# A change to a kernel

A Trainium2 kernel in raw Bass. Each change is traced through the code before it is run; then its result is given, and at the end why.

## The inputs

The reference program's inputs, by name, type and shape:

~~~text
x: float32 [4, 256, 128]
ctx_512: float32 [4, 1601, 64]
L0_attn_Wq: float32 [128, 256]
L0_attn_Wk: float32 [128, 256]
L0_attn_Wv: float32 [128, 256]
L0_attn_Wo: float32 [256, 128]
L0_xattn_Wk: float32 [128, 128]
L0_xattn_bk: float32 [128]
L0_xattn_Wq: float32 [128, 128]
L0_xattn_bq: float32 [128]
L0_xattn_Wv: float32 [128, 128]
L0_xattn_bv: float32 [128]
L0_xattn_Wck: float32 [64, 128]
L0_xattn_bck: float32 [128]
L0_xattn_Wcq: float32 [128, 128]
L0_xattn_bcq: float32 [128]
L0_xattn_Wcv: float32 [64, 128]
L0_xattn_bcv: float32 [128]
L0_xattn_Wp: float32 [128, 128]
L0_xattn_bp: float32 [128]
L0_ffn_gate_W: float32 [8, 128]
L0_ffn_W_gate: float32 [8, 512, 128]
L0_ffn_W_up: float32 [8, 512, 128]
L0_ffn_W_down: float32 [8, 128, 512]
L1_attn_w_qkv: float32 [3072, 128]
L1_attn_w_fproj: float32 [64, 32]
L1_attn_b_fproj: float32 [64]
L1_attn_w_out: float32 [128, 1024]
L1_attn_b_out: float32 [128]
L1_xattn_ln1_g: float32 [128]
L1_xattn_ln1_b: float32 [128]
L1_xattn_ln2_g: float32 [128]
L1_xattn_ln2_b: float32 [128]
L1_xattn_a1_wq: float32 [16, 128, 32]
L1_xattn_a1_wk: float32 [16, 128, 32]
L1_xattn_a1_wv: float32 [16, 128, 32]
L1_xattn_a1_li1_w: float32 [512, 128]
L1_xattn_a1_li1_b: float32 [128]
L1_xattn_a1_lnx_g: float32 [128]
L1_xattn_a1_lnx_b: float32 [128]
L1_xattn_a1_lny_g: float32 [128]
L1_xattn_a1_lny_b: float32 [128]
L1_xattn_a1_ln3_g: float32 [128]
L1_xattn_a1_ln3_b: float32 [128]
L1_xattn_a1_li2_w: float32 [128, 512]
L1_xattn_a1_li2_b: float32 [512]
L1_xattn_a1_li3_w: float32 [512, 128]
L1_xattn_a1_li3_b: float32 [128]
L1_xattn_a2_wq: float32 [16, 128, 32]
L1_xattn_a2_wk: float32 [16, 64, 32]
L1_xattn_a2_wv: float32 [16, 64, 32]
L1_xattn_a2_li1_w: float32 [512, 128]
L1_xattn_a2_li1_b: float32 [128]
L1_xattn_a2_lnx_g: float32 [128]
L1_xattn_a2_lnx_b: float32 [128]
L1_xattn_a2_lny_g: float32 [64]
L1_xattn_a2_lny_b: float32 [64]
L1_xattn_a2_ln3_g: float32 [128]
L1_xattn_a2_ln3_b: float32 [128]
L1_xattn_a2_li2_w: float32 [128, 512]
L1_xattn_a2_li2_b: float32 [512]
L1_xattn_a2_li3_w: float32 [512, 128]
L1_xattn_a2_li3_b: float32 [128]
L1_ffn_centroids: float32 [8, 128]
L1_ffn_ln_g: float32 [8, 128]
L1_ffn_ln_b: float32 [8, 128]
L1_ffn_w1: float32 [8, 512, 128]
L1_ffn_b1: float32 [8, 512]
L1_ffn_w2: float32 [8, 128, 512]
L1_ffn_b2: float32 [8, 128]
~~~

## The kernel

This version passes the check below. Parts that the changes do not touch are left out, as marked.

~~~python
import itertools
from contextlib import ExitStack
import numpy as np
import concourse.bass as bass
from concourse import mybir
F32 = mybir.dt.float32
BF16 = mybir.dt.bfloat16
ALU = mybir.AluOpType
ACT = mybir.ActivationFunctionType
AX = mybir.AxisListType
P = 128
B = 4
N = 256
C = 128
CC = 64
T_CTX = 1601
KT_CTX = -(-T_CTX // P)
TAIL = T_CTX - (KT_CTX - 1) * P
NT = B * N // P
H = 16
BH = B * H
E = 8
F = 512
FB = F // P
# ... lines 25 to 28 left out
EXP_LN = "natural_log_exp_and_others"
# ... lines 30 to 37 left out
    def at(self, n):
        return n + self.base
    def passed(self, n):
        self.base += n
class K:
    def __init__(self):
        self.sems = {}
def columns(widths):
    at, n = {}, 0
    for name, w in widths:
        at[name] = (n, w)
# ... lines 49 to 53 left out
W1, W1_N = columns([("q", 1024), ("qr", 1024), ("k", 1024), ("kr", 1024), ("v", 1024), ("o", 1024),
                    ("cos", N), ("sin", N)])
WF, WF_N = columns([("fp", 128), ("fourier", N)])
# ... lines 57 to 74 left out
def stage_setup(nc, k, ctx, d):
    def sb(name, shape, dt=F32):
        return ctx.enter_context(nc.sbuf_tensor(name, shape, dt))
    k.ps = ctx.enter_context(nc.psum_tensor("ps", [P, 8, 512], F32))
    k.x = sb("x", [P, NT, C])
    k.xT = sb("xT", [P, NT * P])
    k.ident = sb("ident", [P, P])
    k.identb = sb("identb", [P, P], BF16)
# ... lines 83 to 85 left out
    k.ones = sb("ones", [P, P])
# ... lines 87 to 99 left out
        k.sems[name] = Sem(ctx, nc, name)
    sems = k.sems
    with nc.Block() as block:
        @block.sync
        def _(sp):
            for s in sems.values():
                sp.sem_inc(s.s, CREDIT)
            sp.dma_start(k.col[:, :], d["col"]).then_inc(sems["loaded"].s, 16)
            sp.dma_start(k.row[:, :], d["row"].broadcast_to([P, ROW_N])).then_inc(sems["loaded"].s, 16)
            sp.dma_start(k.x[:, :, :], d["x"].rearrange("(t p) c -> p t c", p=P)).then_inc(sems["loaded"].s, 16)
    with nc.Block() as block:
        @block.sync
        def _(sp):
            sp.wait_ge(sems["loaded"].s, sems["loaded"].at(48))
# ... lines 114 to 140 left out
def stage_norm(nc, k, src, dst, gain=None, shift=None):
    vec, act = k.sems["vec"], k.sems["act"]
# ... lines 143 to 168 left out
        def _(a):
            a.preload_act_table_set(EXP_LN)
            a.wait_ge(vec.s, vec.at(2))
            a.activation(k.ln_lg[:, :], k.ln_mv[:, :, 1], ACT.Ln, bias=k.eps[:, 0:1]).then_inc(act.s, 1)
            a.wait_ge(act.s, act.at(1))
            a.activation(k.ln_rs[:, :], k.ln_lg[:, :], ACT.Exp, scale=-0.5).then_inc(act.s, 1)
# ... lines 175 to 177 left out
    mm, read = k.sems["mm"], k.sems["read"]
    with nc.Block() as block:
        @block.tensor
        def _(pe):
            for t in range(NT):
                ins = pe.transpose(k.ps[:, t // 4, (t % 4) * P:(t % 4 + 1) * P], src[:, t, :], k.ident[:, :])
                if t % 4 == 3:
                    ins.then_inc(mm.s, 1)
# ... lines 186 to 201 left out
        def _(sp):
            for dst, src in moves:
                sp.dma_start(dst, src).then_inc(loaded.s, 16)
            sp.wait_ge(loaded.s, loaded.at(16 * len(moves)))
    loaded.passed(16 * len(moves))
class Scratch:
    def __init__(self, nc, name, D, T, which, exact=False, thin=False):
        self.D, self.T = D, T
# ... lines 210 to 214 left out
        shape = (3, BH * D, T) if thin else (self.passes, BH * D, self.spp, T)
# ... lines 216 to 232 left out
    def store(self, sp, sem, row0, tile, col0, width):
        if self.thin:
            sp.dma_start(self.ap[:, bass.ds(row0, P), col0:col0 + width].rearrange("a r t -> r a t"),
                         tile[:, :, :]).then_inc(sem.s, 16)
            return
        for ps, slot, n, part, rep in self.moves:
            i = tile[:, part:part + 1, :].broadcast_to([P, n, width]) if rep else tile[:, part:part + n, :]
            sp.dma_start(self.ap[ps, bass.ds(row0, P), slot:slot + n, col0:col0 + width], i).then_inc(sem.s, 16)
    def load_pairs(self, sp, sem, dst, s, G, low):
        R = self.R
        v = self.ap[0].rearrange("r s t -> (r s) t")[bass.ds(s * (G * R), G * R), :].rearrange(
            "(g two r) t -> two r g t", two=2, g=G // 2)
        for half in range(2):
# ... lines 246 to 248 left out
    def load(self, sp, sem, dst, s, G):
        D, R = self.D, self.R
# ... lines 251 to 257 left out
        for ps in range(self.passes):
# ... lines 259 to 262 left out
        self.D, self.T = D, T
# ... lines 264 to 267 left out
    def store(self, sp, sem, b, t0, n, tile):
        sp.dma_start(self.ap[bass.ds(b * self.NB, self.NB), t0:t0 + n, :].rearrange("k t c -> t k c"),
                     tile[0:n, :].rearrange("p (k c) -> p k c", c=P)).then_inc(sem.s, 16)
RING = 4
LAG = 2
def stage_project(nc, k, name, heads, values):
    mm, read, act, vec, pool = (k.sems[n] for n in ("mm", "read", "act", "vec", "pool"))
    wrote = [k.sems["wrote%d" % n] for n in range(RING)]
    vwrote = [k.sems["vwrote%d" % n] for n in range(RING)]
    units = [(item, c) for item in heads for c in range(2)]
    U = len(units)
    NV = NT if values else 0
    stored = [0] * RING
    before = []
# ... lines 282 to 284 left out
    if values:
        vsrc, vw, vbias, vals = values
        D, DP = vals.D, vals.DP
    with ExitStack() as ctx:
        full = ctx.enter_context(nc.sbuf_tensor(name + "_full", [P, RING, 512], F32))
# ... lines 290 to 296 left out
                    def _(v):
                        v.memset(vt[:, :, :], 1.0)
# ... lines 299 to 346 left out
            def _(g):
                for u in range(U):
                    g.wait_ge(vec.s, vec.at(firsts(u)))
                    g.tensor_tensor(rest[:, u % RING, :], full[:, u % RING, :], part[:, u % RING, 0, :],
                                    ALU.subtract).then_inc(pool.s, 1)
# ... lines 352 to 376 left out
def stage_attention(nc, k, name, T, scale, mask, qs, ks, vals, out):
# ... lines 378 to 383 left out
    NSH = 1 if fp32 else 2
# ... lines 385 to 388 left out
    NS = BH // G
# ... lines 390 to 407 left out
    PIECES = 2 if NSL == 2 else 4
    (scores, scores_read, negmax, shift_t, shift_in, st_ready, exp_done, probs_used, out_read,
     masked, vec, filled, divided, inverted) = (k.sems[n] for n in (
         "scores", "scores_read", "negmax", "shift_t", "shift_in", "st_ready", "exp_done", "probs_used",
         "out_read", "masked", "vec", "filled", "divided", "inverted"))
# ... lines 413 to 420 left out
    with ExitStack() as ctx:
        def sb(n, shape, dtype=F32):
            return ctx.enter_context(nc.sbuf_tensor(name + "_" + n, shape, dtype))
# ... lines 424 to 429 left out
        prob = sb("prob", [P, 2, 1024])
        pm = sb("pm", [P, 2, 2, G, P]) if mask == "after" else None
        mxp = sb("mxp", [P, 2 * G, 4]) if cross else None
        mx = sb("mx", [P, 2, 2 * G])
        negm = sb("negm", [P, 2, 2 * G, NSH], dt)
        sums = sb("sums", [P, 2, 2 * N])
# ... lines 436 to 449 left out
        with nc.Block() as block:
# ... lines 451 to 483 left out
            def _(pe):
                def score_slot(s, buf, j):
# ... lines 486 to 491 left out
                    qt, g0, ng, c = slots[j]
# ... lines 493 to 509 left out
                def shift_rows(s, buf):
# ... lines 511 to 542 left out
                def weigh(s, buf, grp, between=()):
# ... lines 544 to 551 left out
                    for kt in groups[grp]:
                        rows = tile_rows(kt)
                        last = kt == KT - 1
                        for ones in (False,) if folded else (False, True):
                            for g in range(G):
# ... lines 557 to 560 left out
                                if ones or mask != "after":
                                    ins = pe.matmul(o[:, q0:N], w, pr, start=(kt == 0 and not ones), stop=last,
                                                    skip_group_check=True)
# ... lines 564 to 566 left out
                                if kt == 1:
                                    ins = pe.matmul(o[:, 0:P], w, pr[:, 0:P], start=False, stop=last,
                                                    skip_group_check=True)
# ... lines 570 to 615 left out
            def _(v):
                def maxima(s, buf, between=None):
                    v.wait_ge(negmax.s, (s - 1) + negmax.base)
                    held = 0
                    for j, slot in enumerate(slots):
# ... lines 621 to 627 left out
                        qt, g0, ng, c = slot
# ... lines 629 to 638 left out
                    high = negm[:, buf % 2, :, 0]
# ... lines 640 to 652 left out
                def invert(s, buf, piece):
                    if piece == 0 and not folded:
                        v.wait_ge(out_read.s, (s + 1) + out_read.base)
                    w_ = N // PIECES
# ... lines 657 to 660 left out
                def both(s, buf, more=True):
# ... lines 662 to 683 left out
            def _(a):
                def shift(s, buf):
# ... lines 686 to 692 left out
                def step(s, buf, more=True):
                    for grp in range(NG):
# ... lines 695 to 698 left out
                        a.wait_ge(probs_used.s, (s * NG + (grp - 1)) + probs_used.base)
                        banks = k.ps[:, 2 + 2 * ring:4 + 2 * ring, :].rearrange("p a b -> p (a b)")
                        a.activation(prob[0:rows, ring, 0:n], banks[0:rows, 0:n], ACT.Exp,
                                     scale=scale).then_inc(exp_done.s, 1)
                        if grp == min(1, NG - 1) and more:
                            shift(s + 1, (buf + 1) % NBUF)
                    a.wait_ge(divided.s, (s - 1) + divided.base)
                    a.wait_ge(probs_used.s, (s + 1) * NG + probs_used.base)
                    n = N if folded else 2 * N
                    a.activation(sums[:, buf % 2, 0:n], k.ps[:, 6, 0:n], ACT.Copy).then_inc(out_read.s, 1)
# ... lines 709 to 713 left out
            def _(g_):
                if folded:
                    g_.memset(sums[:, :, 0:N], 0.0).then_inc(filled.s, 1)
                    g_.wait_ge(filled.s, filled.at(1))
                if RS > R:
                    for r in (32, 64):
                        g_.memset(qb[r:r + 32, :, :, :, :], 0.0).then_inc(filled.s, 1)
                if paired:
                    for r in (SR, 64 + SR):
                        g_.memset(qz[r:r + NSH, :, :, :], 0.0).then_inc(filled.s, 1)
                    g_.memset(ones_of_k(64 + SR), ONES).then_inc(filled.s, 1)
                if RS == R and not paired:
                    g_.memset(kb[SR:SR + NSH, :, 0, :, :] if fp32 else ones_of_k(SR), 1.0 if fp32 else ONES).then_inc(
                        filled.s, 1)
                g_.wait_ge(filled.s, filled.at(NF))
                def masks(s, buf):
                    keep = k.keep_kq[:, :].unsqueeze(1).broadcast_to([P, G, P])
                    for kt in range(2):
                        ring = (buf * NG + kt) % 2
                        g_.wait_ge(exp_done.s, (s * NG + (kt + 1)) + exp_done.base)
                        g_.wait_ge(probs_used.s, (s * NG + (kt - 1)) + probs_used.base)
                        i = prob[:, ring, :].rearrange("p (g n) -> p g n", g=G)
                        g_.tensor_tensor(pm[:, ring, kt, :, :], i[:, :, kt * P:(kt + 1) * P], keep,
                                         ALU.mult).then_inc(masked.s, 1)
                def divide(s, buf):
                    g_.wait_ge(inverted.s, (s + 1) + inverted.base)
                    g_.tensor_tensor(out[:, bass.ds(s * N, N)], sums[:, buf % 2, 0:N], sums[:, buf % 2, N:2 * N],
                                     ALU.mult).then_inc(divided.s, 1)
                def both(s, buf, more=True):
# ... lines 743 to 750 left out
    for s_, n_ in [(scores, NS * NSL + 3 * folded), (scores_read, NS * NSL + 3 * folded), (negmax, NS),
                   (shift_t, NS), (shift_in, NS), (st_ready, NS * NG), (exp_done, NS * NG),
                   (probs_used, NS * NG), (out_read, NS), (divided, NS), (inverted, NS),
                   (masked, NS * NG if mask == "after" else 0), (vec, VI * NS), (filled, NF), (vfilled, NVF)] \
            + [(o, NS // NBUF * 16 * NDMA) for o in ops] + [(o, NS // 2 * 16 * NVD) for o in arrived]:
        s_.passed(n_)
def stage_output(nc, k, terms, w, bias):
    mm2, vec = k.sems["mm2"], k.sems["vec"]
    nb = w.shape[1] // C
    with nc.Block() as block:
        @block.gpsimd
        def _(g):
            if bias is not None:
                g.tensor_tensor(k.x[:, :, :], k.x[:, :, :], bias.unsqueeze(1).broadcast_to([P, NT, C]),
                                ALU.add).then_inc(k.sems["pool"].s, 1)
        @block.tensor
        def _(pe):
            for t in range(NT):
                todo = [(o, j) for o in terms for j in range(nb)]
                for n, (o, j) in enumerate(todo):
                    c0 = ((t // 2) * nb + j) * N + (t % 2) * P
                    ins = pe.matmul(k.ps[:, t // 4, (t % 4) * P:(t % 4 + 1) * P], o[:, c0:c0 + P],
                                    w[:, j * C:(j + 1) * C], start=(n == 0), stop=(n == len(todo) - 1))
                if t % 4 == 3:
                    ins.then_inc(mm2.s, 1)
        @block.vector
        def _(v):
            if bias is not None:
                v.wait_ge(k.sems["pool"].s, k.sems["pool"].at(1))
            for half in range(2):
                v.wait_ge(mm2.s, mm2.at(half + 1))
                xs = k.x[:, half * 4:half * 4 + 4, :].rearrange("p t c -> p (t c)")
                v.tensor_tensor(xs, k.ps[:, half, :], xs, ALU.add).then_inc(vec.s, 1)
    mm2.passed(2)
# ... lines 785 to 802 stand in the diff
                pe.matmul(k.ps[:, 7, 0:N], sub(wf, WF, "fp", 32), sub(wf, WF, "fourier", 32),
                          start=True, stop=True).then_inc(mm.s, 1)
            @block.scalar
            def _(a):
                a.wait_ge(mm.s, mm.at(1))
                a.activation(fenc[:, :], k.ps[:, 7, 0:N], ACT.Identity,
# ... lines 809 to 879 stand in the diff
        self.max_at, self.made_at = {}, {}
        self.reads = []
        self.groups = groups
        for s in range(-2, groups):
            for p in range(STEPS):
                late = []
                if 0 <= s + 2 < groups and p < 4:
                    late.append(("key", s + 2, p))
                if 0 <= s + 1 < groups and 2 <= p < 6:
                    late.append(("value", s + 1, p - 2))
                if 0 <= s + 1 < groups and p == STEPS - 1:
                    late.append(("shift", s + 1, 0))
                m = [("max", s + 1, n) for n in range(*MAX_AT[p])] if 0 <= s + 1 < groups else []
                early, m = m[0:3], m[3:]
# ... lines 894 to 902 left out
        self.index = {slot: n for n, slot in enumerate(self.reads)}
# ... lines 904 to 911 left out
def stage_context_rows(nc, k, name, ctx_rows, gain, shift, cT):
    mm, read, act, vec, loaded = (k.sems[n] for n in ("mm", "read", "act", "vec", "loaded"))
    W = KT_CTX * P
    order = (0, 2, 1, 3)
    with ExitStack() as ctx:
        def sb(n, shape, dtype=F32):
            return ctx.enter_context(nc.sbuf_tensor(name + "_" + n, shape, dtype))
        rows = sb("rows", [P, B, KT_CTX, CC])
        square = sb("square", [P, 2, KT_CTX, CC])
        both = sb("both", [P, 2, KT_CTX, 2 * CC])
# ... lines 922 to 924 left out
            def _(g):
                g.memset(rows[:, :, KT_CTX - 1, :], 0.0)
        with nc.Block() as block:
            @block.sync
            def _(sp):
                for n, b in enumerate(order):
                    src = ctx_rows[b * T_CTX:(b + 1) * T_CTX, :]
                    sp.dma_start(rows[:, b, 0:KT_CTX - 1, :], src[0:T_CTX - TAIL, :].rearrange(
                        "(t p) c -> p t c", p=P)).then_inc(loaded.s, 16)
                    sp.dma_start(rows[0:TAIL, b, KT_CTX - 1, :], src[T_CTX - TAIL:T_CTX, :]).then_inc(loaded.s, 16)
                    sp.wait_ge(loaded.s, loaded.at(32 * (n + 1)))
            @block.vector
            def _(v):
                def over(a, b):
                    return a[:, b, :].unsqueeze(2).broadcast_to([P, KT_CTX, CC])
                for n, b in enumerate(order):
                    v.wait_ge(loaded.s, loaded.at(32 * (n + 1)))
                    v.tensor_reduce(total[:, b, :], rows[:, b, :, :], AX.X, ALU.add).then_inc(vec.s, 1)
                    v.wait_ge(vec.s, vec.at(6 * n + 1))
                    v.tensor_scalar(mean[:, b, :], total[:, b, :], 1.0 / CC, None, ALU.mult).then_inc(vec.s, 1)
                    v.wait_ge(vec.s, vec.at(6 * n + 2))
                    v.tensor_tensor(rows[:, b, :, :], rows[:, b, :, :], over(mean, b), ALU.subtract).then_inc(vec.s, 1)
                    v.wait_ge(act.s, act.at(3 * n + 1))
                    v.tensor_reduce(total[:, b, :], square[:, n % 2, :, :], AX.X, ALU.add).then_inc(vec.s, 1)
                    v.wait_ge(vec.s, vec.at(6 * n + 4))
                    v.tensor_scalar(var[:, b, :], total[:, b, :], 1.0 / CC, None, ALU.mult).then_inc(vec.s, 1)
                    v.wait_ge(act.s, act.at(3 * n + 3))
                    half = b // 2
                    v.tensor_tensor(both[:, b % 2, :, half * CC:(half + 1) * CC], rows[:, b, :, :], over(rs, b),
                                    ALU.mult).then_inc(vec.s, 1)
                for i in range(2):
                    for q in range(4):
                        w = 512 if q < 3 else P
                        v.wait_ge(mm.s, mm.at(4 * i + q + 1))
                        v.tensor_scalar(cT[:, i * W + q * 512:i * W + q * 512 + w], k.ps[:, 4 * i + q, 0:w], gain, shift,
                                        ALU.mult, ALU.add).then_inc(read.s, 1)
# ... lines 961 to 984 left out
def stage_queries(nc, k, srcT, w, full, high, low):
    mm, act, vec = (k.sems[n] for n in ("mm", "act", "vec"))
    units = [(j, c) for j in range(4) for c in range(2)]
    with nc.Block() as block:
        @block.tensor
        def _(pe):
            for u, (j, c) in enumerate(units):
                pe.matmul(k.ps[:, u, :], w[:, j * P:(j + 1) * P], srcT[:, c * 512:(c + 1) * 512],
                          start=True, stop=True).then_inc(mm.s, 1)
        @block.scalar
        def _(a):
            for u, (j, c) in enumerate(units):
                a.wait_ge(mm.s, mm.at(u + 1))
                a.activation(full[:, j, c * 512:(c + 1) * 512], k.ps[:, u, :], ACT.Copy).then_inc(act.s, 1)
        @block.vector
        def _(v):
            for u, (j, c) in enumerate(units):
                cols = slice(c * 512, (c + 1) * 512)
                v.wait_ge(act.s, act.at(u + 1))
                v.tensor_copy(high[:, j, cols], full[:, j, cols]).then_inc(vec.s, 1)
                v.wait_ge(vec.s, vec.at(2 * u + 1))
                v.tensor_tensor(low[:, j, cols], full[:, j, cols], high[:, j, cols], ALU.subtract).then_inc(vec.s, 1)
# ... lines 1007 to 1009 left out
def stage_cross(nc, k, name, scale, cT, wk, wv, q, qh, ql, out):
    NS = B * 4
    G = 4
# ... lines 1013 to 1015 left out
     split, vec, filled) = (k.sems[n] for n in (
         "scores", "scores_read", "shift_t", "shift_in", "negmax", "st_ready", "exp_done", "probs_used", "out_read",
         "act", "inverted", "divided", "pool", "vec", "filled"))
# ... lines 1019 to 1024 left out
    def half(s):
# ... lines 1026 to 1028 left out
    with ExitStack() as ctx:
        def sb(n, shape, dtype=F32):
            return ctx.enter_context(nc.sbuf_tensor(name + "_" + n, shape, dtype))
# ... lines 1032 to 1037 left out
        prob = sb("prob", [P, 2, G, 512])
        onesb = sb("onesb", [P, P], BF16)
        shiftT = sb("shiftT", [P, 2, N], BF16)
        negm = sb("negm", [P, 2, 2 * G, 32], BF16)
        mxp = sb("mxp", [P, 2 * G, 4])
        mx = sb("mx", [P, 2 * G])
        sums = sb("sums", [P, 2, 2 * N])
        inv = sb("inv", [P, 2, N])
        with nc.Block() as block:
            @block.gpsimd
            def _(g_):
                g_.memset(negm[:, :, :, :], 0.0)
                g_.memset(onesb[:, :], 1.0)
            @block.scalar
            def _(a):
                a.preload_act_table_set(EXP_LN)
        with nc.Block() as block:
            @block.tensor
            def _(pe):
# ... lines 1057 to 1064 left out
                def ring(slot):
# ... lines 1066 to 1069 left out
                    if kind == "max":
                        qt, g, c = n // 16, n // 4 % 4, n % 4
# ... lines 1072 to 1111 left out
                def weigh(s, p):
# ... lines 1113 to 1138 left out
            def _(v):
                for s in range(NS):
                    for n in range(32):
                        slot = ("max", s, n)
                        qt, g, c = n // 16, n // 4 % 4, n % 4
# ... lines 1144 to 1151 left out
                    high, low = negm[:, s % 2, :, 0], negm[:, s % 2, :, 1]
# ... lines 1153 to 1157 left out
            def _(a):
                def exponent(s, p):
# ... lines 1160 to 1165 left out
                    a.activation(prob[0:rows, n % 2, :, 0:w], k.ps[0:rows, 2:6, 0:w], ACT.Exp,
                                 scale=scale).then_inc(exp_done.s, 1)
# ... lines 1168 to 1211 left out
                def divide(s):
                    g_.wait_ge(inverted.s, inverted.at(s + 1))
                    g_.wait_ge(out_read.s, out_read.at(s + 1))
                    g_.tensor_tensor(out[:, s * N:(s + 1) * N], sums[:, s % 2, 0:N], inv[:, s % 2, :],
                                     ALU.mult).then_inc(divided.s, 1)
# ... lines 1217 to 1239 left out
    for s_, n_ in ((scores, 32 * NS), (scores_read, 32 * NS), (made, 9 * NS), (taken, 9 * NS), (negmax, NS),
                   (st_ready, STEPS * NS), (exp_done, STEPS * NS), (probs_used, STEPS * NS), (out_read, NS),
                   (logged, NS), (inverted, NS), (divided, NS), (split, 2 * NS), (vec, 2 * NS),
                   (ops[0], 8 * NDMA * NS), (ops[1], 8 * NDMA * NS)):
        s_.passed(n_)
def stage_context(nc, k, name, wk, wv, kbias, vbias, scratch, vals, cT, pitch):
    D, DP = vals.D, vals.DP
# ... lines 1247 to 1257 left out
    kmm, vmm, act, vec, pool, read = (k.sems[n] for n in ("mm", "mm2", "act", "vec", "pool", "read"))
    wrote = [k.sems["wrote%d" % n] for n in range(RING)]
    vwrote = [k.sems["vwrote%d" % n] for n in range(RING)]
    ND = 16 * scratch.stores
    with ExitStack() as ctx:
        def sb(n, shape, dtype=F32):
            return ctx.enter_context(nc.sbuf_tensor(name + "_" + n, shape, dtype))
        rest = sb("rest", [P, RING, 401])
        part = sb("part", [P, RING, 3, 401], BF16)
        vt = sb("vt", [P, RING, H * DP])
# ... lines 1268 to 1270 left out
                def _(v):
                    v.memset(vt[:, :, :], 1.0)
# ... lines 1273 to 1333 left out
            def _(g):
                for n in range(NK):
                    W = widths[keys[n][2]]
                    g.wait_ge(act.s, act.at(seconds(n, NK)))
                    g.tensor_tensor(part[:, n % RING, 2, 0:W], rest[:, n % RING, 0:W], part[:, n % RING, 1, 0:W],
                                    ALU.subtract).then_inc(pool.s, 1)
# ... lines 1340 to 1368 left out
    mm, vec = k.sems["mm"], k.sems["vec"]
    with nc.Block() as block:
        @block.tensor
        def _(pe):
            for t in range(NT):
                ins = pe.matmul(k.ps[:, 0, t * E:(t + 1) * E], k.xT[:, t * P:(t + 1) * P], w, start=True, stop=True)
            ins.then_inc(mm.s, 1)
        @block.vector
        def _(v):
            v.wait_ge(mm.s, mm.at(1))
            v.tensor_scalar(dst[:, :, :].rearrange("p t e -> p (t e)"), k.ps[:, 0, 0:NT * E], scale, None,
                            ALU.mult).then_inc(vec.s, 1)
    mm.passed(1)
    vec.passed(1)
def stage_sinkhorn(nc, k, la):
    mm, vec, act = k.sems["mm"], k.sems["vec"], k.sems["act"]
    REST = SINK_ITERS - 1
    with ExitStack() as ctx:
        def sb(n, shape):
            return ctx.enter_context(nc.sbuf_tensor("sink_" + n, shape, F32))
# ... lines 1389 to 1467 left out
def stage_top(nc, k, name, score, weight, top, gains=None):
    vec = k.sems["vec"]
    with ExitStack() as ctx:
        def sb(n, shape):
            return ctx.enter_context(nc.sbuf_tensor(name + "_" + n, shape, F32))
# ... lines 1473 to 1503 left out
def stage_experts(nc, k, name, srcT, w_in, w_down, weight, gated):
    mm, mm2, read, act, vec = (k.sems[n] for n in ("mm", "mm2", "read", "act", "vec"))
    weights = (k.sems["weights0"], k.sems["weights1"])
    nw = 2 if gated else 1
    U = 2 * FB
    with ExitStack() as ctx:
        def sb(n, shape, dtype=F32):
            return ctx.enter_context(nc.sbuf_tensor(name + "_" + n, shape, dtype))
# ... lines 1512 to 1611 left out
def stage_expert_bias(nc, k, weight, b2):
    mm, read = k.sems["mm"], k.sems["read"]
# ... lines 1614 to 1627 left out
            def _(v):
                v.wait_ge(mm.s, mm.at(1))
                v.tensor_copy(wT[:, :], k.ps[0:E, 0:2, :].rearrange("p a b -> p (a b)")).then_inc(read.s, 1)
                v.wait_ge(mm.s, mm.at(2))
                v.tensor_tensor(k.x[:, :, :].rearrange("p t c -> p (t c)"),
                                k.ps[:, 2:4, :].rearrange("p a b -> p (a b)"),
                                k.x[:, :, :].rearrange("p t c -> p (t c)"), ALU.add).then_inc(read.s, 1)
    mm.passed(2)
    read.passed(2)
def stage_mlp(nc, k, name, srcT, w2, b2, w3, bias):
    mm, mm2, act, vec = (k.sems[n] for n in ("mm", "mm2", "act", "vec"))
# ... lines 1639 to 1642 left out
            def _(g):
                g.tensor_tensor(k.x[:, :, :], k.x[:, :, :], bias.unsqueeze(1).broadcast_to([P, NT, C]), ALU.add)
            @block.tensor
            def _(pe):
                for u in range(2 * FB):
                    c, f = u // FB, u % FB
                    pe.wait_ge(act.s, act.at(u - 3))
                    pe.matmul(k.ps[:, u % 4, :], w2[:, f * P:(f + 1) * P], srcT[:, c * 512:(c + 1) * 512],
                              start=True, stop=True).then_inc(mm.s, 1)
            @block.scalar
            def _(a):
                for u in range(2 * FB):
                    c, f = u // FB, u % FB
                    a.wait_ge(mm.s, mm.at(u + 1))
                    a.activation(hid[:, f, c * 512:(c + 1) * 512], k.ps[:, u % 4, :], ACT.Gelu,
                                 bias=b2[:, f:f + 1]).then_inc(act.s, 1)
# ... lines 1659 to 1662 left out
            def _(pe):
                for t in range(NT):
                    for f in range(FB):
                        ins = pe.matmul(k.ps[:, t // 4, (t % 4) * P:(t % 4 + 1) * P], hid[:, f, t * P:(t + 1) * P],
                                        w3[:, f * C:(f + 1) * C], start=(f == 0), stop=(f == FB - 1))
                    if t % 4 == 3:
                        ins.then_inc(mm2.s, 1)
            @block.vector
            def _(v):
                for half in range(2):
                    v.wait_ge(mm2.s, mm2.at(half + 1))
                    xs = k.x[:, half * 4:half * 4 + 4, :].rearrange("p t c -> p (t c)")
                    v.tensor_tensor(xs, k.ps[:, half, :], xs, ALU.add).then_inc(vec.s, 1)
    mm2.passed(2)
    vec.passed(2)
def stage_add(nc, k, dst, a, b=None):
    with nc.Block() as block:
        @block.gpsimd
        def _(g):
            if b is None:
                g.tensor_copy(dst[:, :, :], a[:, :, :])
            else:
                g.tensor_tensor(dst[:, :, :], a[:, :, :], b[:, :, :], ALU.add)
def stage_sigmoid_of_best(nc, k, logits, best, weight):
    vec, act = k.sems["vec"], k.sems["act"]
    with nc.Block() as block:
        @block.vector
        def _(v):
            v.tensor_reduce(best[:, :], logits[:, :, :], AX.X, ALU.max).then_inc(vec.s, 1)
            v.wait_ge(act.s, act.at(1))
            v.tensor_scalar(best[:, :], best[:, :], 1.0, None, ALU.add).then_inc(vec.s, 1)
# ... lines 1694 to 1699 left out
        def _(a):
            a.wait_ge(vec.s, vec.at(1))
            a.activation(best[:, :], best[:, :], ACT.Exp, scale=-1.0).then_inc(act.s, 1)
    vec.passed(3)
    act.passed(1)
def decoder(nc, d, out):
    k = K()
    with ExitStack() as whole:
        def sb_in(ctx, name, shape, dtype=F32):
            return ctx.enter_context(nc.sbuf_tensor(name, shape, dtype))
# ... lines 1710 to 1715 left out
        with ExitStack() as ctx:
# ... lines 1717 to 1731 left out
            with ExitStack() as c2:
# ... lines 1733 to 1737 left out
                heads = [(k.xT, sub(w0, W0, "xq"), col("xq"), q1, 0),
                         (k.xT, sub(w0, W0, "xk"), col("xk"), k1, 0),
                         (k.xT, sub(w0, W0, "xcq"), col("xcq"), qc, 0)]
                stage_project(nc, k, "p1", heads, (k.xT, sub(w0, W0, "xv"), row("xv"), v1))
                with ExitStack() as c3:
                    cT0 = sb_in(c3, "cT0", [P, B * T_CTX])
# ... lines 1744 to 1746 left out
                stage_attention(nc, k, "a1", N, 8 ** -0.5, "causal", q1, k1, v1, o1)
                stage_attention(nc, k, "ac", T_CTX, 8 ** -0.5, None, qc, kc, vc, oc)
                stage_output(nc, k, [o1, oc], sub(w0, W0, "xp"), row("xp"))
            stage_norm(nc, k, k.x, k.x)
            stage_transpose(nc, k, k.x, [(k.xT, None, None)])
            with ExitStack() as c2:
                plan = sb_in(c2, "plan", [P, NT, E])
                kept = sb_in(c2, "kept", [P, NT, E])
                weight = sb_in(c2, "weight0", [P, NT, E])
                stage_logits(nc, k, sub(w0, W0, "gate"), plan, -1.0 / SINK_EPS)
                stage_sinkhorn(nc, k, plan)
                stage_add(nc, k, kept, plan)
                stage_top(nc, k, "top0", plan, weight, 2,
                          [kept[:, :, r:r + 1].broadcast_to([P, NT, E]) for r in range(2)])
                stage_experts(nc, k, "e0", k.xT, d["e0_in"], d["e0_down"], weight, True)
            stage_norm(nc, k, k.x, k.x)
        stage_transpose(nc, k, k.x, [(k.xT, None, None)])
        with ExitStack() as ctx:
# ... lines 1765 to 1775 stand in the diff
            wx = sb_in(ctx, "wx", [P, WX_N])
            wc1 = sb_in(ctx, "wc1", [P, WC1_N])
            xx = sb_in(ctx, "xx", [P, NT, C])
            keep = sb_in(ctx, "keep", [P, NT, C])
            z = sb_in(ctx, "z", [P, NT, C])
            yT = sb_in(ctx, "yT", [P, NT * P])
            cent = sb_in(ctx, "cent", [P, E])
            lny = COL["a2lny_g"][0]
            stage_load(nc, k, [(k.col[CC:P, lny:lny + 2], d["col"][0:CC, lny:lny + 2]), (cent[:, :], d["cent"]), (wc1[0:CC, :], d["wc1"]), (wc1[CC:P, :], d["wc1"])])
            stage_add(nc, k, xx, k.x)
            for unit in ("a1", "a2"):
                ln = "ln1" if unit == "a1" else "ln2"
                stage_load(nc, k, [(wx[:, :], d["w" + unit])])
                stage_norm(nc, k, k.x, k.x, row(ln + "_g"), row(ln + "_b"))
                stage_add(nc, k, keep, k.x)
                stage_norm(nc, k, k.x, z)
                with ExitStack() as c2:
                    oo = sb_in(c2, unit + "o", [P, BH // 4 * N])
                    if unit == "a1":
                        qs, ks = (Scratch(nc, unit + which, 32, N, which) for which in "qk")
                        vv = Values(nc, unit + "v", 32, N)
                        stage_transpose(nc, k, z, [(k.xT, col(unit + "lnx_g"), col(unit + "lnx_b")),
                                                   (yT, col(unit + "lny_g"), col(unit + "lny_b"))])
                        qa, ka = WX["q"][0], WX["k"][0]
                        heads = [(k.xT, wx[:, qa + j * P:qa + (j + 1) * P], None, qs, j * P) for j in range(4)]
                        heads += [(yT, wx[:, ka + j * P:ka + (j + 1) * P], None, ks, j * P) for j in range(4)]
                        stage_project(nc, k, "p" + unit, heads, (yT, sub(wx, WX, "v"), None, vv))
# ... lines 1803 to 1837 left out
            def _(sp):
                o = k.sems["out"]
                sp.dma_start(out.rearrange("(t p) c -> p t c", p=P), k.x[:, :, :]).then_inc(o.s, 16)
                sp.wait_ge(o.s, o.at(16))
def layout(i):
# ... lines 1843 to 1867 left out
    turn = np.concatenate([np.arange(1, hd, 2), np.arange(0, hd, 2)])
# ... lines 1869 to 1875 left out
    d["wf"] = pack(WF, WF_N, {"fp": np.tile(i["L1_attn_w_fproj"].T, (1, 2)), "fourier": fourier}, 32)
# ... lines 1877 to 1926 left out
~~~

## The check

Each version is built for the chip and then run in the instruction-level simulator with its race detector on. The run must end, and the outputs must be finite and agree with the reference within bounds. A version can fail by a data race, a semaphore race, a deadlock, NaN or inf, wrong values, a read of memory that it has not written, or a refusal by the build. The simulator fills memory that was never written with NaN and refuses most reads of bytes that still belong to an earlier tile.

## Change 1, to the kernel above

~~~diff
--- before.py
+++ after.py
@@ -785,18 +785,17 @@
     vec.passed(2)
     if bias is not None:
         k.sems["pool"].passed(1)
-def stage_project_rotary(nc, k, w1, wf, qs, ks, values):
-    mm, read, vec, pool, act = (k.sems[n] for n in ("mm", "read", "vec", "pool", "act"))
-    wrote = (k.sems["wrote0"], k.sems["wrote1"])
-    D = 64
+def stage_project_rotary(nc, k, w1, wf, q, kk, vv):
+    mm, mm2, act, vec, turn, pool = (k.sems[n] for n in ("mm", "mm2", "act", "vec", "read", "pool"))
     units = [(which, j, c) for which in "qk" for j in range(8) for c in range(2)]
     vunits = [(t, half) for t in range(NT) for half in range(2)]
-    vwrote = [k.sems["vwrote%d" % n] for n in range(RING)]
+    U, DEEP = len(units), 3
+    alone = [u % 3 == 2 for u in range(U)]
+    done_by_pool = [sum(1 + alone[i] for i in range(u + 1)) for u in range(U)]
+    done_by_vec = [sum(not alone[i] for i in range(u + 1)) for u in range(U)]
     with ExitStack() as ctx:
-        vt = ctx.enter_context(nc.sbuf_tensor("rot_vt", [P, RING, H * D], F32))
         fenc = ctx.enter_context(nc.sbuf_tensor("fenc", [P, N], F32))
-        turned = ctx.enter_context(nc.sbuf_tensor("turned", [P, 2, 2, 512], F32))
-        full = ctx.enter_context(nc.sbuf_tensor("rot_full", [P, 2, 512], F32))
+        turned = ctx.enter_context(nc.sbuf_tensor("turned", [P, DEEP, 2, 512], F32))
         with nc.Block() as block:
             @block.tensor
             def _(pe):
@@ -809,71 +808,231 @@
                              bias=sub(k.col, COL, "fp")).then_inc(act.s, 1)
         mm.passed(1)
         act.passed(1)
+        def place(u):
+            which, j, c = units[u]
+            o = (q if which == "q" else kk)[:, j, c * 512:(c + 1) * 512]
+            return o, o.rearrange("p (b n) -> p b n", b=2)
+        f3 = fenc[:, :].unsqueeze(1).broadcast_to([P, 2, N])
         with nc.Block() as block:
             @block.tensor
             def _(pe):
                 for u, (which, j, c) in enumerate(units):
-                    pe.wait_ge(vec.s, vec.at(2 * (u - 1)))
+                    if u > 1:
+                        pe.wait_ge(turn.s, turn.at(2 * (u - 1)))
                     for r, suffix in enumerate(("", "r")):
                         a0 = W1[which + suffix][0] + j * P
                         ins = pe.matmul(k.ps[:, (u % 2) * 2 + r, :], w1[:, a0:a0 + P],
                                         k.xT[:, c * 512:(c + 1) * 512], start=True, stop=True)
                     ins.then_inc(mm.s, 1)
-                for u, (t, half) in enumerate(vunits):
-                    pe.wait_ge(act.s, act.at(u - 3))
-                    a0 = W1["v"][0] + half * 512
-                    pe.matmul(k.ps[:, 4 + u % 4, :], k.xT[:, t * P:(t + 1) * P], w1[:, a0:a0 + 512],
-                              start=True, stop=True).then_inc(mm.s, 1)
+                    if u % 2 == 1:
+                        n = u // 2
+                        t, half = vunits[n]
+                        if n >= 4:
+                            pe.wait_ge(act.s, act.at(n - 3))
+                        a0 = W1["v"][0] + half * 512
+                        pe.matmul(k.ps[:, 4 + n % 4, :], k.xT[:, t * P:(t + 1) * P], w1[:, a0:a0 + 512],
+                                  start=True, stop=True).then_inc(mm2.s, 1)
             @block.vector
             def _(v):
-                for u, (which, j, c) in enumerate(units):
+                def join(u):
+                    if not alone[u]:
+                        v.wait_ge(pool.s, pool.at(done_by_pool[u]))
+                        o = place(u)[0]
+                        v.tensor_tensor(o, turned[:, u % DEEP, 0, :], turned[:, u % DEEP, 1, :],
+                                        ALU.add).then_inc(vec.s, 1)
+                for u in range(U):
                     v.wait_ge(mm.s, mm.at(u + 1))
-                    v.wait_ge(pool.s, pool.at(2 * (u - 1)))
+                    if u >= DEEP:
+                        v.wait_ge(pool.s, pool.at(done_by_pool[u - DEEP]))
+                        v.wait_ge(vec.s, vec.at(done_by_vec[u - DEEP]))
                     for r, table in enumerate(("cos", "sin")):
-                        v.tensor_tensor(turned[:, u % 2, r, :].rearrange("p (b n) -> p b n", b=2),
+                        v.tensor_tensor(turned[:, u % DEEP, r, :].rearrange("p (b n) -> p b n", b=2),
                                         k.ps[:, (u % 2) * 2 + r, :].rearrange("p (b n) -> p b n", b=2),
                                         sub(w1, W1, table).unsqueeze(1).broadcast_to([P, 2, N]),
-                                        ALU.mult).then_inc(vec.s, 1)
+                                        ALU.mult).then_inc(turn.s, 1)
+                    if u > 0:
+                        join(u - 1)
+                join(U - 1)
             @block.gpsimd
             def _(g):
-                for u, (which, j, c) in enumerate(units):
-                    g.wait_ge(vec.s, vec.at(2 * u + 2))
-                    g.wait_ge(wrote[u % 2].s, wrote[u % 2].at(16 * (u // 2)))
-                    g.tensor_tensor(full[:, u % 2, :], turned[:, u % 2, 0, :], turned[:, u % 2, 1, :],
-                                    ALU.add).then_inc(pool.s, 1)
-                    g.wait_ge(pool.s, pool.at(2 * u + 1))
-                    f3 = full[:, u % 2, :].rearrange("p (b n) -> p b n", b=2)
-                    g.tensor_tensor(f3, f3, fenc[:, :].unsqueeze(1).broadcast_to([P, 2, N]),
-                                    ALU.add).then_inc(pool.s, 1)
+                for u in range(U):
+                    g.wait_ge(turn.s, turn.at(2 * u + 1))
+                    t3 = turned[:, u % DEEP, 0, :].rearrange("p (b n) -> p b n", b=2)
+                    g.tensor_tensor(t3, t3, f3, ALU.add).then_inc(pool.s, 1)
+                    if alone[u]:
+                        g.wait_ge(turn.s, turn.at(2 * u + 2))
+                        g.wait_ge(pool.s, pool.at(done_by_pool[u] - 1))
+                        g.tensor_tensor(place(u)[0], turned[:, u % DEEP, 0, :], turned[:, u % DEEP, 1, :],
+                                        ALU.add).then_inc(pool.s, 1)
             @block.scalar
             def _(a):
-                for u, (t, half) in enumerate(vunits):
-                    a.wait_ge(mm.s, mm.at(len(units) + u + 1))
-                    a.wait_ge(vwrote[t % RING].s, vwrote[t % RING].at(16 * (t // RING)))
-                    a.activation(vt[:, t % RING, half * 512:(half + 1) * 512], k.ps[:, 4 + u % 4, :],
+                for n, (t, half) in enumerate(vunits):
+                    a.wait_ge(mm2.s, mm2.at(n + 1))
+                    a.activation(vv[:, t, half * 512:(half + 1) * 512], k.ps[:, 4 + n % 4, :],
                                  ACT.Copy).then_inc(act.s, 1)
-            @block.sync
-            def _(sp):
-                for u, (which, j, c) in enumerate(units):
-                    sp.wait_ge(pool.s, pool.at(2 * u + 2))
-                    dst = (qs if which == "q" else ks).ap[0].rearrange("(b r) s t -> r b (s t)", b=B)
-                    sp.dma_start(dst[j * P:(j + 1) * P, 2 * c:2 * c + 2, :],
-                                 full[:, u % 2, :].rearrange("p (b n) -> p b n", b=2)).then_inc(wrote[u % 2].s, 16)
-                for t in range(NT):
-                    sp.wait_ge(act.s, act.at(2 * t + 2))
-                    values.store(sp, vwrote[t % RING], t // 2, (t % 2) * P, P, vt[:, t % RING, :])
-                for n in range(2):
-                    sp.wait_ge(wrote[n].s, wrote[n].at(16 * len(units) // 2))
-                for n in range(RING):
-                    sp.wait_ge(vwrote[n].s, vwrote[n].at(16 * NT // RING))
-    mm.passed(len(units) + len(vunits))
-    vec.passed(2 * len(units))
-    pool.passed(2 * len(units))
+    mm.passed(U)
+    mm2.passed(len(vunits))
+    turn.passed(2 * U)
+    vec.passed(done_by_vec[-1])
+    pool.passed(done_by_pool[-1])
     act.passed(len(vunits))
-    for w_ in vwrote:
-        w_.passed(16 * NT // RING)
-    for n in range(2):
-        wrote[n].passed(16 * len(units) // 2)
+def stage_wide(nc, k, name, scale, q, kk, vv, out):
+    NS, D = B * 8, 64
+    (scores, scores_read, negmax, shift_t, shift_in, st_ready, exp_done, probs_used, sums_used, out_read, logged, inverted,
+     divided, added, vec) = (k.sems[n] for n in (
+         "scores", "scores_read", "negmax", "shift_t", "shift_in", "st_ready", "exp_done", "probs_used", "mm2", "out_read",
+         "act", "inverted", "divided", "pool", "vec"))
+    with ExitStack() as ctx:
+        def sb(n, shape, dtype=F32):
+            return ctx.enter_context(nc.sbuf_tensor(name + "_" + n, shape, dtype))
+        prob = sb("prob", [P, 3, 2, 2, N])
+        both = sb("both", [P, 2, 2, N])
+        onesb = sb("onesb", [P, P], BF16)
+        shiftT = sb("shiftT", [P, 2, N], BF16)
+        negm = sb("negm", [P, 2, 4, D], BF16)
+        mx = sb("mx", [P, 2, 4])
+        sums = sb("sums", [P, 2, 2 * N])
+        inv = sb("inv", [P, 2, N])
+        def head(h):
+            return slice(D * h, D * h + D)
+        def at(s):
+            return s // 8, s % 8
+        with nc.Block() as block:
+            @block.gpsimd
+            def _(g_):
+                g_.memset(negm[:, :, :, :], 0.0)
+            @block.vector
+            def _(v):
+                v.memset(onesb[:, :], 1.0)
+            @block.scalar
+            def _(a):
+                a.preload_act_table_set(EXP_LN)
+        with nc.Block() as block:
+            @block.tensor
+            def _(pe):
+                def plain_scores(s):
+                    b, j = at(s)
+                    if s > 0:
+                        pe.wait_ge(scores_read.s, scores_read.at(2 * s))
+                    for qt in range(2):
+                        for h in range(2):
+                            ins = pe.matmul(k.ps[:, h, qt * N:(qt + 1) * N], q[head(h), j, b * N + qt * P:b * N + (qt + 1) * P],
+                                            kk[head(h), j, b * N:(b + 1) * N], start=True, stop=True)
+                            if qt == 1:
+                                ins.then_inc(scores.s, 1)
+                def shift_rows(s):
+                    pe.wait_ge(negmax.s, negmax.at(s + 1))
+                    pe.wait_ge(shift_in.s, shift_in.at(s))
+                    for qt in range(2):
+                        for h in range(2):
+                            ins = pe.matmul(k.ps[head(h), 7, qt * P:(qt + 1) * P], negm[:, s % 2, 2 * h + qt, :],
+                                            k.identb[:, :], start=True, stop=True)
+                    ins.then_inc(shift_t.s, 1)
+                def transposed_scores(s):
+                    b, j = at(s)
+                    if s > 1:
+                        pe.wait_ge(exp_done.s, exp_done.at(s - 1))
+                    pe.wait_ge(shift_in.s, shift_in.at(s + 1))
+                    for t in range(2):
+                        for h in range(2):
+                            pe.matmul(k.ps[:, 2 + s % 2 * 2 + h, t * N:(t + 1) * N],
+                                      kk[head(h), j, b * N + t * P:b * N + (t + 1) * P], q[head(h), j, b * N:(b + 1) * N],
+                                      start=True, stop=False)
+                        for h in range(2):
+                            ins = pe.matmul(k.ps[:, 2 + s % 2 * 2 + h, t * N:(t + 1) * N], onesb[head(h), :],
+                                            shiftT[head(h), s % 2, :], start=False, stop=True)
+                    ins.then_inc(st_ready.s, 1)
+                def weigh(s):
+                    b, j = at(s)
+                    pe.wait_ge(exp_done.s, exp_done.at(s + 1))
+                    pe.wait_ge(out_read.s, out_read.at(s))
+                    for t in range(2):
+                        for h in range(2):
+                            ins = pe.matmul(k.ps[head(h), 6, 0:N], vv[:, 2 * b + t, j * P + h * D:j * P + (h + 1) * D],
+                                            prob[:, s % 3, h, t, :], start=(t == 0), stop=(t == 1), skip_group_check=True)
+                    ins.then_inc(probs_used.s, 1)
+                    pe.wait_ge(added.s, added.at(s + 1))
+                    for h in range(2):
+                        ins = pe.matmul(k.ps[head(h), 6, N:2 * N], k.ones[:, 0:D], both[:, s % 2, h, :],
+                                        start=False, stop=True, skip_group_check=True)
+                    ins.then_inc(sums_used.s, 1)
+                for s in range(-3, NS):
+                    if 0 <= s + 2 < NS:
+                        shift_rows(s + 2)
+                    if s + 3 < NS:
+                        plain_scores(s + 3)
+                    if s >= 0:
+                        weigh(s)
+                    if 0 <= s + 2 < NS:
+                        transposed_scores(s + 2)
+            @block.vector
+            def _(v):
+                for s in range(NS):
+                    for h in range(2):
+                        v.wait_ge(scores.s, scores.at(2 * s + h + 1))
+                        v.tensor_reduce(mx[:, s % 2, 2 * h:2 * h + 2], k.ps[:, h, :].rearrange("p (q n) -> p q n", q=2),
+                                        AX.X, ALU.max).then_inc(scores_read.s, 1)
+                    v.wait_ge(scores_read.s, scores_read.at(2 * s + 2))
+                    if s > 1:
+                        v.wait_ge(shift_t.s, shift_t.at(s - 1))
+                    high, low = negm[:, s % 2, :, 0], negm[:, s % 2, :, 1]
+                    v.tensor_scalar(high, mx[:, s % 2, :], -1.0, None, ALU.mult).then_inc(vec.s, 1)
+                    v.wait_ge(vec.s, vec.at(s + 1))
+                    v.scalar_tensor_tensor(out=low, in0=mx[:, s % 2, :], scalar=-1.0, in1=high,
+                                           op0=ALU.mult, op1=ALU.subtract).then_inc(negmax.s, 1)
+            @block.scalar
+            def _(a):
+                def exponent(s):
+                    a.wait_ge(st_ready.s, st_ready.at(s + 1))
+                    if s > 2:
+                        a.wait_ge(probs_used.s, probs_used.at(s - 2))
+                        a.wait_ge(added.s, added.at(s - 2))
+                    b0 = 2 + s % 2 * 2
+                    a.activation(prob[:, s % 3, :, :, :].rearrange("p h t n -> p (h t n)"),
+                                 k.ps[:, b0:b0 + 2, :].rearrange("p a b -> p (a b)"), ACT.Exp,
+                                 scale=scale).then_inc(exp_done.s, 1)
+                def shift(s):
+                    a.wait_ge(shift_t.s, shift_t.at(s + 1))
+                    if s > 1:
+                        a.wait_ge(st_ready.s, st_ready.at(s - 1))
+                    a.activation(shiftT[:, s % 2, :], k.ps[:, 7, 0:N], ACT.Copy).then_inc(shift_in.s, 1)
+                def results(s):
+                    a.wait_ge(sums_used.s, sums_used.at(s + 1))
+                    if s > 1:
+                        a.wait_ge(divided.s, divided.at(s - 1))
+                    a.activation(sums[:, s % 2, N:2 * N], k.ps[:, 6, N:2 * N], ACT.Ln).then_inc(logged.s, 1)
+                    a.activation(sums[:, s % 2, 0:N], k.ps[:, 6, 0:N], ACT.Copy).then_inc(out_read.s, 1)
+                    a.wait_ge(logged.s, logged.at(s + 1))
+                    a.activation(inv[:, s % 2, :], sums[:, s % 2, N:2 * N], ACT.Exp, scale=-1.0).then_inc(inverted.s, 1)
+                for s in range(-3, NS):
+                    if 0 <= s + 2 < NS:
+                        shift(s + 2)
+                    if s >= 0:
+                        results(s)
+                    if 0 <= s + 2 < NS:
+                        exponent(s + 2)
+            @block.gpsimd
+            def _(g_):
+                def add(s):
+                    g_.wait_ge(exp_done.s, exp_done.at(s + 1))
+                    if s > 1:
+                        g_.wait_ge(sums_used.s, sums_used.at(s - 1))
+                    g_.tensor_tensor(both[:, s % 2, :, :], prob[:, s % 3, :, 0, :], prob[:, s % 3, :, 1, :],
+                                     ALU.add).then_inc(added.s, 1)
+                def divide(s):
+                    g_.wait_ge(inverted.s, inverted.at(s + 1))
+                    g_.wait_ge(out_read.s, out_read.at(s + 1))
+                    g_.tensor_tensor(out[:, s * N:(s + 1) * N], sums[:, s % 2, 0:N], inv[:, s % 2, :],
+                                     ALU.mult).then_inc(divided.s, 1)
+                for s in range(NS):
+                    add(s)
+                    if s > 0:
+                        divide(s - 1)
+                divide(NS - 1)
+    for s_, n_ in ((scores, 2 * NS), (scores_read, 2 * NS), (negmax, NS), (shift_t, NS), (shift_in, NS), (st_ready, NS),
+                   (exp_done, NS), (probs_used, NS), (sums_used, NS), (out_read, NS), (logged, NS), (inverted, NS),
+                   (divided, NS), (added, NS), (vec, NS)):
+        s_.passed(n_)
 class Turns:
     def __init__(self, groups, tiles):
         self.slots = {}
@@ -1765,11 +1924,11 @@
             w1 = sb_in(ctx, "w1", [P, W1_N])
             wf = sb_in(ctx, "wf", [32, WF_N])
             o2 = sb_in(ctx, "o2", [P, BH // 2 * N])
-            q2, k2 = Scratch(nc, "q2", 64, N, "q", True), Scratch(nc, "k2", 64, N, "k", True)
-            v2 = Values(nc, "v2", 64, N)
             stage_load(nc, k, [(w1[:, :], d["w1"]), (wf[:, :], d["wf"])])
-            stage_project_rotary(nc, k, w1, wf, q2, k2, v2)
-            stage_attention(nc, k, "a2", N, 64 ** -0.5, None, q2, k2, v2, o2)
+            with ExitStack() as c2:
+                q2, k2, v2 = (sb_in(c2, n, [P, 8, B * N]) for n in ("q2", "k2", "v2"))
+                stage_project_rotary(nc, k, w1, wf, q2, k2, v2)
+                stage_wide(nc, k, "a2", 64 ** -0.5, q2, k2, v2, o2)
             stage_output(nc, k, [o2], sub(w1, W1, "o"), row("out"))
         stage_norm(nc, k, k.x, k.x)
         with ExitStack() as ctx:
~~~

### Trace

1. Inventory, in diff order.
 - `stage_project_rotary` signature: SBUF `q, kk, vv` replace the DRAM scratch; `turn` is the `read` semaphore, `mm2` is added, `vt` and `full` go, `turned` gets three slots.
 - PE: Q/K into banks 0-3, V into banks 4-7, interleaved.
 - Vector: multiplies into `turned`, plus a new `join`. Pool: adds `f3`, and does the last add when `alone`. Scalar: V goes to `vv`. The sync block goes.
 - `stage_wide`: banks 0-1 scores, 2-5 transposed scores, 6 output and sums, 7 shift; fifteen semaphores.
 - Decoder: `q2, k2, v2` of `[P, 8, B * N]`.

2. Space. Each of `q2, k2, v2` takes 32768 B, so 98304. `w1` 26624, `wf` 1536 and `o2` 32768 bring it to 159232. `stage_wide` adds 12288 + 4096 + 256 + 1024 + 1024 + 32 + 4096 + 2048 = 24864, making 184096. `x`, `xT`, `ident`, `identb` and `ones` add 9472, making 193568. About 208 KiB is usable, leaving about 19,200 B for `col`, `row` and other setup tensors whose widths are left out. The total cannot be formed; nothing printed exceeds the limit.

3. Rotary PE. Unit 0 writes banks 0,1 and unit 1 writes 2,3. Unit 2 waits `turn.at(2)`, both reads of unit 0. Unit 31 waits turn 60, units 0-29. V trip n=4 waits `act.at(1)` before reusing bank 4; n=15 waits act 12, which covers n=11. The PSUM reuse closes.

4. Pool. `alone` holds at u=2,5,...,29. `done_by_pool` runs 1, 2, 4, 5, 6, 8. At u=2 Pool waits turn 5, adds `f3` into half 0 (pool 3), waits turn 6 and pool 3, then writes `q` (pool 4). Both inputs of that last add are covered, including half 1.

5. Slot reuse on Vector. At u=3 slot 0 is rewritten after `pool.at(1)` and `vec.at(1)`, so join(0) has finished. At u=5 slot 2 waits pool 4 and vec 2, covering Pool's lone add. This write-after-read is explicitly ordered even for Vector against itself.

6. Does `join` have both its inputs? It waits only `v.wait_ge(pool.s, pool.at(done_by_pool[u]))`, then reads `turned[:, u % DEEP, 0, :]` and `turned[:, u % DEEP, 1, :]`. Half 0 is last written by Pool, so that wait covers it. Half 1 is written by Vector with r=1, which makes turn 2u+2.
 - u=0: Pool's add waited `turn.at(1)`, so pool 1 proves turn 1, not turn 2. Before join(0), Vector also waited `mm.at(2)`, but PE unit 1 has no turn wait.
 - u=15: join(15) runs in trip 16. The wait `mm.at(17)` carries PE's turn 30, units 0-14. Pool's count for unit 15 carries turn 31. Half 1 needs turn 32.
 - u=31: join(31) follows join(30). Pool's unit 31 carries turn 63; half 1 needs 64.
 No semaphore path orders the r=1 write before join's read.

7. Can the queue close this? The Trainium skill's VectorE page says the DRAIN does not make a same-engine read-after-write safe, and that a semaphore or one intervening DVE op removed the stale read when measured. Here two multiplies intervene, and for u=31 join(30) does. Silicon values would probably be right, but that measurement is no semaphore edge. A detector that asks for an edge between a Vector write and a Vector read finds none. The finding stands as an unordered access, with uncertainty about what the detector credits.

8. Wide scores. Heads use row tiles 0-63 and 64-127 and write different banks: 0/1, and 2/3 or 4/5. `plain_scores(1)` waits scores_read 2, both reductions of s=0. In `transposed_scores` a head's group at t=0 is completed before `start=True` at t=1 clears its bank's bits, so no partial sum is lost. s=2 waits `exp_done.at(1)` before reusing banks 2,3; s=31 waits 30.

9. Shift. `negm` is zeroed, then columns 0 and 1 carry high and low. The matmul gives 64 rows, and `onesb` sums them to high+low. Bank 7 is rewritten after shift_in s. `shiftT` slot reuse at s=2 waits st_ready 1. `negm` at s=2 waits shift_t 1. `mx` at s=2 is behind scores for s=2, issued after PE waited negmax 2. All closed.

10. Bank 6. `start=(t == 0)` clears each head's two quadrants; columns N:2N then find clear bits and overwrite with `start=False`. That agrees with the Trainium skill's PSUM rule. For reuse, weigh(s) waits out_read s, on the Copy issued after Ln. ScalarE is strict FIFO per the skill, so the earlier Ln is taken as finished with it.

11. Rings and progress. `prob` slot 0 at s=3 waits probs_used 1 and added 1. `both` at s=2 waits sums_used 1. `sums` at s=2 waits divided 1, which follows inverted 1. PE trip -2 needs shift_in 1, which ACT's trip -2 gives; weigh(0) needs exp_done 1, from the same ACT trip, and added 1 from Pool. Trip 31 has only weigh, results and divide. No cycle appears.

12. Layout. Group s=8b+j writes `out` columns s*N; `stage_output` with nb=8 reads `((t // 2) * nb + j) * N`, the same group. `vv[:, 2 * b + t, ...]` matches token tiles. The totals passed on (32, 16, 64, 22, 42, 16) match the rotary increments.

13. Forecast. Values, progress and PSUM use look sound. The leading fault is half 1 of `turned`, read in `join` with no wait that carries turn 2u+2, present on every schedule from the first unit. A detector that accepts in-order Vector execution would let it pass; the hidden part of the space total is a smaller risk.

Verdict before the run: it fails with a data race (chance of passing: 42 in 100).

### Result

The version failed with a data race.

~~~text
RaceCondition: Single-core race (core 0)
READ(turned) without proper synchronization with prior op WRITE(turned) which is DVE instruction #1403, but this READ is only synchronized with DVE instructions through #1402.
Prior Instruction I-9316 : DVE TensorTensor out=[dt.float32@turned_set+512:[[3072, 128], [1, 512]]] in=[dt.float32@ps_set+512:[[4096, 128], [1, 512]], dt.float32@w1_set+6400:[[6656, 128], [0, 2], [1, 256]]] op=AluOpType.mult  update:S[read]++1
Current Instruction I-9321 : DVE TensorTensor wait:S[pool]>=48 out=[dt.float32@q2_set:[[8192, 128], [1, 512]]] in=[dt.float32@turned_set:[[3072, 128], [1, 512]], dt.float32@turned_set+512:[[3072, 128], [1, 512]]] op=AluOpType.add  update:S[vec]++1
~~~

## Trying a fix

Step 6 found this fault. I-9316 (#1403) is unit 0's sine multiply into half 1, turn 2; I-9321 is `join(0)`, where `pool` >= 48 carries only #1402, turn 1. `join` must wait for turn 2u+2 itself.

~~~diff
--- before.py
+++ after.py
@@ -838,4 +838,5 @@
                     if not alone[u]:
                         v.wait_ge(pool.s, pool.at(done_by_pool[u]))
+                        v.wait_ge(turn.s, turn.at(2 * u + 2))
                         o = place(u)[0]
                         v.tensor_tensor(o, turned[:, u % DEEP, 0, :], turned[:, u % DEEP, 1, :],
~~~

The added wait orders half 1's multiply before `join` reads it. Both multiplies of unit u precede `join(u)` in Vector's queue, including turn 64 for unit 31, so it cannot deadlock, and no total changes. The build and its space total held. The remaining risk is `stage_wide`, which the stopped run may never have reached; its waits close on recount, though its PSUM bits and values are untested. Chance of passing: 85 in 100.

The patched version passed the check.

The run confirms that the added wait clears the race and that nothing else in the check fails, `stage_wide` included; the patched version was not run on a chip. The patch cures the fault with one ordering edge and keeps the whole change. It gives up only `join` reading half 1 on queue order alone. Pool's first add could wait for `turn.at(2 * u + 2)` instead, but that would hold that add until the second multiply finishes.

## Why change 1 failed

The message shows the rule: a Vector read of what Vector wrote needs a wait or an explicit drain after the write, and queue order does not count. Before the change Pool added the two halves, behind `vec.at(2 * u + 2)`, which carried both multiplies.

Harm on a chip was not tested. By the measurement that step 7 cites from the Trainium skill's VectorE page, the intervening operations would remove the stale read, but that is no general guarantee.

The trace in hindsight. The forecast of a data race was right, and step 6 decided it. Step 7 weighed the intervening operations correctly and left open whether the detector credits queue order; the message settles that it does not.

Step 11 is false in "Trip 31 has only weigh, results and divide": Pool also runs `add(31)`, whose increment `weigh(31)` needs through `added.at(32)`, and Vector runs its maxima for s=31. No cycle follows: `add(31)` waits for `exp_done.at(32)`, which `exponent(31)` gives in ScalarE's trip 29, and for `sums_used.at(30)`, which `weigh(29)` gives, and neither depends on `weigh(31)`.

Step 2 could not form the space total because setup widths are left out. The build reached simulation, so space sufficed. The patched version leaves `stage_wide` unchanged and passes, which settles its ordering for the checker only.

To carry over. When an operation is moved to another engine, trace the latest write of each of its inputs separately, those written by its own new engine included. An increment on another engine's compute instruction proves that engine's own compute up to it and what its waits carried, directly or through other engines; here that covered one half of `turned`.
